# A change to a kernel

A Trainium2 kernel in Tile for eight cores. Each change is traced through the code before it is run; then its result is given, and at the end why.

## The inputs

From the reference program:

~~~python
kernel_name = 'mk_prb_d1_jaxref_r4_463ead'
~~~

The reference program's inputs, by name, type and shape, before any split over the cores:

~~~text
L0_attn_q: bfloat16 [8, 512, 256]
L0_attn_k: bfloat16 [1, 1024, 256]
L0_attn_v: bfloat16 [1, 1024, 256]
L0_attn_scale_factor: bfloat16 [1]
L0_attn_dropout_p: bfloat16 [1]
L0_ffn_Wfc_s: bfloat16 [256, 1024]
L0_ffn_bfc_s: bfloat16 [1024]
L0_ffn_Wproj_s: bfloat16 [1024, 256]
L0_ffn_bproj_s: bfloat16 [256]
L0_ffn_Wr: bfloat16 [256, 8]
L0_ffn_Wfc: bfloat16 [8, 256, 1024]
L0_ffn_bfc: bfloat16 [8, 1024]
L0_ffn_Wproj: bfloat16 [8, 1024, 256]
L0_ffn_bproj: bfloat16 [8, 256]
~~~

## The kernel

This version passes the check below.

~~~python
import concourse.bass as bass
from concourse import mybir
from concourse.libnrt import PhysicalAddress, get_dma_mask_from_physical, logical_to_physical_core_id
from concourse.masks import make_identity
BF = mybir.dt.bfloat16
F32 = mybir.dt.float32
I32 = mybir.dt.int32
U32 = mybir.dt.uint32
ACT = mybir.ActivationFunctionType
ALU = mybir.AluOpType
AX = mybir.AxisListType
P, T, D, S, HID, NE = 128, 4, 256, 1024, 1024, 8
NH = HID // P
ROWS = 512
CBS = (40, 40, 40, 28, 20, 12, 8, 0)
CB = max(CBS)
C = P + CB
OV = ROWS - P
BOOST = (16384.0, 8192.0)
SYNC = mybir.DependencyInfo(mybir.DependencyClass.Sync, mybir.DependencyReason.DATA)
def input_shard_spec():
    return {"L0_attn_q": (("core_a", "core_b", "hbm"), None, None)}
def kernel(tc, ins, outs):
    nc = tc.nc
    out = outs[0]
    q, k, v = ins["L0_attn_q"], ins["L0_attn_k"], ins["L0_attn_v"]
    xs = nc.dram_tensor("xs_disp", [NE * ROWS, D], BF)
    ys = nc.dram_tensor("ys_disp", [NE * ROWS, D], BF)
    xsv = xs[:, :].rearrange("(g r) d -> g r d", g=NE // 2)
    ysv = ys[:, :].rearrange("(g r) d -> g r d", g=NE // 2)
    def rows_a(v, g):
        return v[g, 0:2 * P].rearrange("(r s) d -> r s d", s=2)
    def rows_b(v, g):
        return v[g, 2 * P:2 * P + 2 * CBS[2 * g]]
    with (
        tc.sbuf_pool(name="cst", bufs=1) as cst,
        tc.sbuf_pool(name="wk", bufs=2) as wk,
        tc.psum_pool(name="ps", bufs=2) as ps,
    ):
        def bank(shape, dt, name, tag):
            return ps.tile(shape, dt, name=name, tag=tag)
        def after(dma, inst):
            tc.add_manual_dep(dma.ins, inst.ins.name, SYNC, reason="keeps the DMA queues short while rows are dispatched")
        with tc.manual_schedule():
            x = cst.tile([P, T, D], BF, name="x")
            qv = q[0].rearrange("(t p) d -> p t d", p=P)
            nc.sync.dma_start(out=x[:, 0:2, :], in_=qv[:, 0:2, :])
            nc.scalar.dma_start(out=x[:, 2:4, :], in_=qv[:, 2:4, :])
            wr = cst.tile([P, 2, NE], BF, name="wr")
            nc.scalar.dma_start(out=wr[:], in_=ins["L0_ffn_Wr"].rearrange("(c p) e -> p c e", p=P))
            wfs = cst.tile([P, 2, HID], BF, name="wfs")
            nc.sync.dma_start(out=wfs[:], in_=ins["L0_ffn_Wfc_s"].rearrange("(c p) h -> p c h", p=P))
            wf = [cst.tile([P, 2, HID], BF, name=f"wf{e}") for e in range(NE)]
            wp = [cst.tile([P, NH, D], BF, name=f"wp{e}") for e in range(NE)]
            def src(w, e):
                return w[e] if e < 2 else w[bass.ds(at[e], 1)].rearrange("o a b -> (o a) b")
            def load_wf(e):
                return nc.sync.dma_start(out=wf[e][:], in_=src(ins["L0_ffn_Wfc"], e).rearrange("(c p) h -> p c h", p=P))
            def load_wp(e):
                return nc.sync.dma_start(out=wp[e][:], in_=src(ins["L0_ffn_Wproj"], e).rearrange("(h p) d -> p h d", p=P))
            load_wf(0)
            zero = cst.tile([P, 3 * D], BF, name="zero")
            nc.vector.memset(zero[:], 0.0)
            wt = cst.tile([P, 512], BF, name="wt")
            nc.vector.memset(wt[:], 0.0)
            bfr = cst.tile([72, P], BF, name="bfr")
            nc.sync.dma_start(out=bfr[0:64, :], in_=ins["L0_ffn_bfc"].rearrange("e (h p) -> (e h) p", p=P))
            nc.sync.dma_start(out=bfr[64:72, :], in_=ins["L0_ffn_bfc_s"].rearrange("(h p) -> h p", p=P))
            bp9 = cst.tile([P, D], BF, name="bp9")
            nc.gpsimd.memset(bp9[:], 0.0)
            ksb = cst.tile([P, 8, D], BF, name="ksb")
            wps = cst.tile([P, NH, D], BF, name="wps")
            vsb = cst.tile([P, 8, D], BF, name="vsb")
            nc.sync.dma_start(out=wps[:], in_=ins["L0_ffn_Wproj_s"].rearrange("(h p) d -> p h d", p=P))
            nc.sync.dma_start(out=xsv[1:, 0:2 * C].rearrange("g (p i) d -> p g (i d)", i=3),
                              in_=zero[0:2 * C // 3].unsqueeze(1).broadcast_to([2 * C // 3, NE // 2 - 1, 3 * D]))
            nc.sync.dma_start(out=ksb[:], in_=k[0].rearrange("(j p) d -> p j d", p=P))
            load_wp(0)
            load_wf(1)
            load_wp(1)
            ident = cst.tile([P, P], BF, name="ident")
            make_identity(nc, ident[:])
            onesf = cst.tile([1, P], F32, name="onesf")
            nc.vector.memset(onesf[:], 1.0)
            epst = cst.tile([P, 1], F32, name="epst")
            nc.vector.memset(epst[:], 1e-5)
            warm = cst.tile([P, 1], F32, name="warm")
            nc.scalar.activation(warm[:], epst[:], ACT.Sqrt, bias=epst[:])
            ones = cst.tile([P, P], BF, name="ones")
            nc.vector.memset(ones[:], 1.0)
            neg1 = cst.tile([P, P], BF, name="neg1")
            nc.vector.memset(neg1[:], -1.0)
            upper = cst.tile([P, P], BF, name="upper")
            nc.gpsimd.memset(upper[:], 1.0)
            nc.gpsimd.affine_select(out=upper[:], in_=upper[:], pattern=[[1, P]], compare_op=ALU.is_gt,
                                    fill=0.0, base=0, channel_multiplier=-1)
            eio = cst.tile([P, NE], F32, name="eio")
            nc.gpsimd.iota(eio[:], pattern=[[1, NE]], base=0, channel_multiplier=0, allow_small_or_imprecise_dtypes=True)
            ekey = cst.tile([P, NE], F32, name="ekey")
            nc.gpsimd.iota(ekey[:], pattern=[[1, NE]], base=0, channel_multiplier=0, allow_small_or_imprecise_dtypes=True)
            nc.gpsimd.tensor_scalar(out=ekey[:], in0=ekey[:], scalar1=1.0 / 16, scalar2=None, op0=ALU.mult)
            for e in range(2):
                nc.gpsimd.memset(ekey[:, e:e + 1], BOOST[e])
            sio = cst.tile([P, C], BF, name="sio")
            nc.gpsimd.iota(sio[:], pattern=[[1, C]], base=1, channel_multiplier=0, allow_small_or_imprecise_dtypes=True)
            g9 = cst.tile([P, T, P], BF, name="g9")
            nc.gpsimd.memset(g9[:], 0.0)
            nc.gpsimd.memset(g9[:, :, 8:9], 1.0)
            nc.gpsimd.dma_start(out=bp9[0:8, :], in_=ins["L0_ffn_bproj"][:, :])
            nc.gpsimd.dma_start(out=bp9[8:9, :], in_=ins["L0_ffn_bproj_s"][:].unsqueeze(0))
            warm_ps = bank([P, 512], F32, "warm_ps", "s")
            def heat(n):
                for i in range(n):
                    nc.tensor.matmul(warm_ps[:], lhsT=wt[:, 0:P], rhs=wt[:], start=True, stop=True)
            heat(5)
            st = cst.tile([P, T, 6], F32, name="st")
            mv = cst.tile([P, T, 2], F32, name="mv")
            nr = cst.tile([P, T, 2], F32, name="nr")
            for t in range(T + 1):
                if t < T:
                    nc.vector.bn_stats(out=st[:, t, :], in_=x[:, t, :])
                if t > 0:
                    nc.vector.bn_aggr(out=mv[:, t - 1, :], in_=st[:, t - 1, :])
            sd = cst.tile([P, T], F32, name="sd")
            xT = cst.tile([P, T, 2, P], BF, name="xT")
            for g in range(2):
                pt = bank([P, 4, P], BF, "xT_ps", "tr")
                for i in range(4):
                    t, c = 2 * g + i // 2, i % 2
                    nc.tensor.transpose(pt[:, i, :], x[:, t, c * P:(c + 1) * P], ident[:])
                if g:
                    nc.scalar.activation(sd[:], mv[:, :, 1], ACT.Sqrt, bias=epst[:])
                nc.scalar.copy(xT[:, 2 * g:2 * g + 2].rearrange("p t c n -> p (t c) n"), pt[:])
            heat(2)
            rt_ps = bank([P, T + 1, NE], F32, "rt_ps", "y")
            lg_ps, cs_ps = rt_ps[:, 0:T], rt_ps[:, T]
            for c in range(2):
                nc.tensor.matmul(cs_ps, lhsT=neg1[:], rhs=wr[:, c, :], start=(c == 0), stop=(c == 1))
            for t in range(T):
                for c in range(2):
                    nc.tensor.matmul(lg_ps[:, t, :], lhsT=xT[:, t, c, :], rhs=wr[:, c, :], start=(c == 0), stop=(c == 1))
            heat(1)
            nc.scalar.activation(warm[:], epst[:], ACT.Gelu_apprx_tanh)
            mcs = cst.tile([P, T, NE], F32, name="mcs")
            lg = cst.tile([P, T, NE], F32, name="lg")
            nc.vector.reciprocal(nr[:, :, 0], sd[:])
            nc.vector.scalar_tensor_tensor(out=nr[:, :, 1], in0=mv[:, :, 0], scalar=-1.0, in1=nr[:, :, 0],
                                           op0=ALU.mult, op1=ALU.mult)
            xn = [cst.tile([P, D], BF, name=f"xn{t}") for t in range(T)]
            for t in range(T):
                (nc.gpsimd if t == 3 else nc.vector).tensor_scalar(out=xn[t][:], in0=x[:, t, :], scalar1=nr[:, t, 0:1], scalar2=nr[:, t, 1:2],
                                        op0=ALU.mult, op1=ALU.add)
            nc.vector.tensor_tensor(out=mcs[:], in0=mv[:, :, 0:1].broadcast_to([P, T, NE]),
                                    in1=cs_ps.unsqueeze(1).broadcast_to([P, T, NE]), op=ALU.mult)
            nc.vector.tensor_tensor(out=lg[:], in0=lg_ps, in1=mcs[:], op=ALU.add)
            xnT = cst.tile([P, 2, T * P], BF, name="xnT")
            pts = [bank([P, T * P], BF, "xnT_ps", "tr") for c in range(2)]
            for t in range(T):
                for c in range(2):
                    nc.tensor.transpose(pts[c][:, t * P:(t + 1) * P], xn[t][:, c * P:(c + 1) * P], ident[:])
            mx = cst.tile([P, T, 8], F32, name="mx")
            ix = cst.tile([P, T, 8], U32, name="ix")
            nc.vector.tensor_copy(xnT[:, 0, :], pts[0][:])
            nc.scalar.copy(xnT[:, 1, :], pts[1][:])
            for t in range(T):
                nc.vector.max(mx[:, t, :], lg[:, t, :])
            mm = cst.tile([P, T, NE], BF, name="mm")
            nc.vector.tensor_tensor(out=mm[:], in0=lg[:], in1=mx[:, :, 1:2].broadcast_to([P, T, NE]), op=ALU.is_ge)
            bf_ps = bank([P, 72], BF, "bf_ps", "s")
            nc.tensor.transpose(bf_ps[:], bfr[:], ident[0:72, 0:72])
            bfc = cst.tile([P, 72], F32, name="bfc")
            nc.vector.tensor_copy(bfc[:], bf_ps[:])
            for t in range(T):
                nc.vector.max_index(ix[:, t, :], mx[:, t, :], lg[:, t, :])
            ixf = cst.tile([P, T, 2], F32, name="ixf")
            nc.vector.tensor_copy(ixf[:], ix[:, :, 0:2])
            m12 = cst.tile([P, 2, T, NE], F32, name="m12")
            eiob = eio[:].unsqueeze(1).broadcast_to([P, T, NE])
            for j in range(2):
                nc.vector.tensor_tensor(out=m12[:, j], in0=eiob, in1=ixf[:, :, j:j + 1].broadcast_to([P, T, NE]), op=ALU.is_equal)
            gd = cst.tile([P, T], F32, name="gd")
            nc.vector.tensor_tensor(out=gd[:], in0=mx[:, :, 0], in1=mx[:, :, 1], op=ALU.subtract)
            nc.vector.tensor_tensor(out=gd[:], in0=gd[:], in1=nr[:, :, 0], op=ALU.mult)
            kx_ps = bank([P, 16], F32, "kx_ps", "y")
            xt_ps, bc_ps = kx_ps[:, 0:8], kx_ps[:, 8:16]
            for j in range(8):
                nc.tensor.matmul(xt_ps[:, j:j + 1], lhsT=x[0:1, j // 2, (j % 2) * P:(j % 2 + 1) * P], rhs=ones[0:1, 0:1],
                                 start=True, stop=True)
            nc.tensor.matmul(bc_ps, lhsT=onesf[:], rhs=nr[0:1, :, :].rearrange("p t s -> p (t s)"), start=True, stop=True)
            hsh = cst.tile([P, NH, T * P], BF, name="hsh")
            last = [None]
            def shared1(h):
                h_ps = bank([P, T * P], F32, "hsh_ps", "hs"[h % 2])
                for c in range(2):
                    nc.tensor.matmul(h_ps[:], lhsT=wfs[:, c, h * P:(h + 1) * P], rhs=xnT[:, c, :], start=(c == 0), stop=(c == 1))
                last[0] = nc.scalar.activation(hsh[:, h, :], h_ps[:], ACT.Gelu_apprx_tanh, bias=bfc[:, 64 + h:65 + h])
            shared1(0)
            rk_ps = bank([P, T, NE], F32, "rk_ps", "y")
            n_ps = bank([P, NE], F32, "n_ps", "tr")
            for i in range(T):
                nc.tensor.matmul(n_ps[:], lhsT=ones[:], rhs=mm[:, i, :], start=(i == 0), stop=(i == T - 1))
            for t in range(T):
                nc.tensor.matmul(rk_ps[:, t, :], lhsT=upper[:], rhs=mm[:, t, :], start=True, stop=(t == 0))
                for i in range(t):
                    nc.tensor.matmul(rk_ps[:, t, :], lhsT=ones[:], rhs=mm[:, i, :], start=False, stop=(i == t - 1))
            for h in range(1, 4):
                shared1(h)
            key = cst.tile([P, NE], F32, name="key")
            nc.vector.tensor_tensor(out=key[:], in0=n_ps[:], in1=ekey[:], op=ALU.add)
            rkm = cst.tile([P, T, NE], F32, name="rkm")
            nc.vector.scalar_tensor_tensor(out=rkm[:], in0=rk_ps[:, 0:T], scalar=1.0, in1=mm[:], op0=ALU.add, op1=ALU.mult)
            sel = cst.tile([P, T, 2 * C], BF, name="sel")
            def onehot(i):
                t, s = divmod(i, 2)
                nc.vector.tensor_scalar(out=sel[:, t, s * C:(s + 1) * C], in0=sio[:],
                                        scalar1=rkm[:, t, s:s + 1], scalar2=None, op0=ALU.is_equal)
            big = cst.tile([P, NE, NE], F32, name="big")
            nc.vector.tensor_tensor(out=big[:], in0=key[:].unsqueeze(1).broadcast_to([P, NE, NE]),
                                    in1=key[:].unsqueeze(2).broadcast_to([P, NE, NE]), op=ALU.is_gt)
            top = cst.tile([P, 8], F32, name="top")
            order = cst.tile([P, 8], U32, name="order")
            nc.vector.max(top[:], key[:])
            posn = cst.tile([P, NE], I32, name="posn")
            with nc.allow_low_precision(reason="a sum of eight zeros and ones, exact in int32"):
                nc.vector.tensor_reduce(out=posn[:], in_=big[:], axis=AX.X, op=ALU.add)
            nc.vector.max_index(order[:], top[:], key[:])
            region = cst.tile([P, NE], I32, name="region")
            ebase = cst.tile([P, NE], I32, name="ebase")
            nc.vector.tensor_scalar(out=region[:], in0=posn[:], scalar1=1, scalar2=(2 * ROWS).bit_length() - 1,
                                    op0=ALU.arith_shift_right, op1=ALU.arith_shift_left)
            onehot(0)
            nc.vector.scalar_tensor_tensor(out=ebase[:], in0=posn[:], scalar=1, in1=region[:], op0=ALU.bitwise_and, op1=ALU.bitwise_or)
            onehot(1)
            pos = cst.tile([P, T, NE], F32, name="pos")
            nc.vector.scalar_tensor_tensor(out=pos[:], in0=rk_ps[:], scalar=2.0, in1=ebase[:].unsqueeze(1).broadcast_to([P, T, NE]),
                                           op0=ALU.mult, op1=ALU.add)
            onehot(2)
            slf = cst.tile([P, 2, T], F32, name="slf")
            tmp = cst.tile([P, 2, T, NE], F32, name="tmp")
            nc.vector.tensor_tensor(out=tmp[:], in0=m12[:], in1=pos[:].unsqueeze(1).broadcast_to([P, 2, T, NE]), op=ALU.mult)
            onehot(3)
            nc.vector.tensor_reduce(out=slf[:], in_=tmp[:], axis=AX.X, op=ALU.add)
            onehot(4)
            sli = cst.tile([P, 2, T], I32, name="sli")
            nc.vector.tensor_copy(sli[:], slf[:])
            for i in range(5, 8):
                onehot(i)
            scat = []
            flag = cst.tile([P, 2], F32, name="flag")
            sent = []
            for t in range(T):
                for j in range(2):
                    i = nc.gpsimd.indirect_dma_start(out=xs[:, :], out_offset=bass.IndirectOffsetOnAxis(ap=sli[:, j, t:t + 1], axis=0),
                                                     in_=xn[t][:], in_offset=None)
                    for o in scat:
                        tc.declare_no_dep(i.ins, o.ins, reason="distinct slot rows")
                    scat.append(i)
                    if len(scat) in (5, 8):
                        sent.append(nc.gpsimd.memset(flag[:, len(sent):len(sent) + 1], 0.0))
            for h in range(4, 6):
                shared1(h)
            caps = cst.tile([P, NE], F32, name="caps")
            for p in range(NE):
                nc.vector.memset(caps[:, p:p + 1], P + CBS[p] + 0.5 + (BOOST[p] if p < 2 else 0.0))
            gs = cst.tile([P, T, 2], F32, name="gs")
            gt = cst.tile([P, T], F32, name="gt")
            nc.scalar.activation(gt[:], gd[:], ACT.Tanh, scale=0.5)
            for h in range(6, NH):
                shared1(h)
            at = [nc.values_load(order[0:1, p:p + 1], engines=[mybir.EngineType.SP], min_val=0, max_val=NE - 1) if p > 1 else p
                  for p in range(NE)]
            after(load_wf(2), last[0])
            for hf in range(2):
                r = slice(hf * NH // 2, (hf + 1) * NH // 2)
                after(nc.sync.dma_start(out=wp[2][:, r, :], in_=src(ins["L0_ffn_Wproj"], 2).rearrange("(h p) d -> p h d", p=P)[:, r, :]), sent[hf])
            xa = cst.tile([P, NE, D], BF, name="xa")
            xb = cst.tile([2 * CB, NE // 2, D], BF, name="xb")
            def load_xs(g):
                nc.sync.dma_start(out=xa[:, 2 * g:2 * g + 2, :], in_=rows_a(xsv, g))
                nc.sync.dma_start(out=xb[0:2 * CBS[2 * g], g, :], in_=rows_b(xsv, g))
            load_xs(1)
            load_wf(3)
            load_xs(2)
            load_wp(3)
            load_wf(4)
            load_xs(3)
            load_wp(4)
            for e in range(5, NE):
                load_wf(e)
                load_wp(e)
            nc.sync.dma_start(out=vsb[:], in_=v[0].rearrange("(j p) d -> p j d", p=P))
            nc.vector.tensor_scalar(out=gs[:, :, 0], in0=gt[:], scalar1=0.5, scalar2=0.5, op0=ALU.mult, op1=ALU.add)
            nc.vector.tensor_scalar(out=gs[:, :, 1], in0=gt[:], scalar1=-0.5, scalar2=0.5, op0=ALU.mult, op1=ALU.add)
            dg = cst.tile([P, T, 2, P], BF, name="dg")
            gm = cst.tile([P, 2, T, NE], F32, name="gm")
            for j in range(2):
                nc.vector.tensor_tensor(out=gm[:, j], in0=m12[:, j], in1=gs[:, :, j:j + 1].broadcast_to([P, T, NE]), op=ALU.mult)
            nc.vector.tensor_tensor(out=g9[:, :, 0:8], in0=gm[:, 0], in1=gm[:, 1], op=ALU.add)
            ks = cst.tile([P, 8, D], BF, name="ks")
            kT = cst.tile([P, 2, S], BF, name="kT")
            def kscale(j):
                nc.vector.tensor_scalar(out=ks[:, j, :], in0=ksb[:, j, :], scalar1=scl[:, j // 2, j % 2:j % 2 + 1], scalar2=None,
                                        op0=ALU.mult)
            def ktrans(i):
                hf, c = divmod(i, 2)
                pt = bank([P, 512], BF, "kT_ps", "tr")
                for j in range(4):
                    nc.tensor.transpose(pt[:, j * P:(j + 1) * P], ks[:, 4 * hf + j, c * P:(c + 1) * P], ident[:])
                nc.vector.tensor_copy(kT[:, c, hf * 512:(hf + 1) * 512], pt[:])
            att = {}
            def qk(t, hf):
                if hf == 0:
                    att[t] = []
                s_ps = bank([P, 512], F32, "s_ps", "hs"[t % 2])
                for c in range(2):
                    nc.tensor.matmul(s_ps[:], lhsT=xnT[:, c, t * P:(t + 1) * P],
                                     rhs=kT[:, c, hf * 512:(hf + 1) * 512], start=(c == 0), stop=(c == 1))
                att[t].append(s_ps)
            def smax(t):
                nm2 = wk.tile([P, 2], F32, name="nm2")
                for hf in range(2):
                    nc.vector.tensor_reduce(out=nm2[:, hf:hf + 1], in_=att[t][hf][:], axis=AX.X, op=ALU.max, negate=True)
                nmax = wk.tile([P, 1], F32, name="nmax")
                nc.vector.tensor_tensor(out=nmax[:], in0=nm2[:, 0:1], in1=nm2[:, 1:2], op=ALU.min)
                att[t].append(nmax)
            def sexp(t):
                s0, s1, nmax = att[t]
                pr = wk.tile([P, S], BF, name="pr")
                den2 = wk.tile([P, 2], F32, name="den2")
                for hf in range(2):
                    nc.scalar.activation(pr[:, hf * 512:(hf + 1) * 512], (s0, s1)[hf][:], ACT.Exp, bias=nmax[:],
                                         accum_out=den2[:, hf:hf + 1])
                att[t] = (pr, den2)
            def tp(t):
                pr, den2 = att[t]
                pT = []
                for hf in range(2):
                    pT.append(wk.tile([P, 512], BF, name=f"pT{hf}"))
                    pt = bank([P, 512], BF, "pT_ps", ("tr", "y")[hf])
                    for j in range(4):
                        nc.tensor.transpose(pt[:, j * P:(j + 1) * P], pr[:, (4 * hf + j) * P:(4 * hf + j + 1) * P], ident[:])
                    (nc.scalar.copy if (t, hf) in ((1, 0), (3, 1)) else nc.vector.tensor_copy)(pT[hf][:], pt[:])
                rden = wk.tile([P, 1], F32, name="rden")
                nc.vector.tensor_tensor(out=rden[:], in0=den2[:, 0:1], in1=den2[:, 1:2], op=ALU.add)
                nc.vector.reciprocal(rden[:], rden[:])
                att[t] = (pT, rden)
            pre = [cst.tile([P, D], F32, name=f"pre{t}") for t in range(T)]
            base = [cst.tile([P, D], F32, name=f"base{t}") for t in range(T)]
            gs2 = cst.tile([P, T, 2], F32, name="gs2")
            sli2 = cst.tile([P, 2, T], I32, name="sli2")
            def by_expert():
                w = cst.tile([P, T], F32, name="w")
                dif = cst.tile([P, 2, T], F32, name="dif")
                sl2 = cst.tile([P, 2, T], F32, name="sl2")
                at12 = cst.tile([P, 2, T], F32, name="at12")
                nc.vector.tensor_tensor(out=tmp[:], in0=m12[:], in1=posn[:].unsqueeze(1).unsqueeze(1).broadcast_to([P, 2, T, NE]), op=ALU.mult)
                nc.vector.tensor_reduce(out=at12[:], in_=tmp[:], axis=AX.X, op=ALU.add)
                nc.vector.tensor_tensor(out=w[:], in0=at12[:, 0], in1=at12[:, 1], op=ALU.is_gt)
                nc.vector.tensor_tensor(out=dif[:, 0], in0=slf[:, 1], in1=slf[:, 0], op=ALU.subtract)
                nc.vector.tensor_tensor(out=dif[:, 1], in0=gs[:, :, 1], in1=gs[:, :, 0], op=ALU.subtract)
                nc.vector.tensor_tensor(out=dif[:], in0=dif[:], in1=w[:].unsqueeze(1).broadcast_to([P, 2, T]), op=ALU.mult)
                for j in range(2):
                    op = (ALU.add, ALU.subtract)[j]
                    nc.vector.tensor_tensor(out=sl2[:, j], in0=slf[:, j], in1=dif[:, 0], op=op)
                    nc.vector.tensor_tensor(out=gs2[:, :, j], in0=gs[:, :, j], in1=dif[:, 1], op=op)
                nc.vector.tensor_copy(sli2[:], sl2[:])
            def diag(t):
                for j in range(2):
                    nc.vector.tensor_scalar(out=dg[:, t, j, :], in0=ident[:], scalar1=gs2[:, t, j:j + 1], scalar2=None, op0=ALU.mult)
            def pv(t, dst, acc):
                pT, rden = att[t]
                o_ps = bank([P, D], F32, "o_ps", "tr")
                for j in range(8):
                    nc.tensor.matmul(o_ps[:], lhsT=pT[j // 4][:, j % 4 * P:(j % 4 + 1) * P], rhs=vsb[:, j, :], start=(j == 0), stop=(j == 7))
                nc.vector.scalar_tensor_tensor(out=dst[:], in0=o_ps[:], scalar=rden[:], in1=acc, op0=ALU.mult, op1=ALU.add)
            gT = cst.tile([P, T * P], BF, name="gT")
            fps = {}
            def shared2(t, lo=0, hi=NH + 1):
                if lo == 0:
                    fps[t] = bank([P, D], F32, "f_ps", "y")
                for h in range(lo, hi):
                    if h < NH:
                        a, b = hsh[:, h, t * P:(t + 1) * P], wps[:, h, :]
                    else:
                        a, b = gT[:, t * P:(t + 1) * P], bp9[:]
                    nc.tensor.matmul(fps[t][:], lhsT=a, rhs=b, start=(h == 0), stop=(h == NH))
                if hi == NH + 1:
                    nc.vector.tensor_tensor(out=base[t][:], in0=fps[t][:], in1=x[:, t, :], op=ALU.add)
            def addrows(t):
                fps[t] = bank([P, D], F32, "f_ps", "yhsh"[t])
                for j in range(2):
                    nc.tensor.matmul(fps[t][:], lhsT=dg[:, t, j, :], rhs=gat[t][j][:], start=(j == 0), stop=(j == 1))
            def dispatch0():
                xe[0] = wk.tile([P, 2, 2 * C], BF, name="xe")
                for c in range(2):
                    pt = bank([P, 2 * C], F32, "xd_ps", "tr")
                    for t in range(T):
                        nc.tensor.matmul(pt[:], lhsT=xn[t][:, c * P:(c + 1) * P], rhs=sel[:, t, :], start=(t == 0), stop=(t == T - 1))
                    (nc.vector.tensor_copy, nc.scalar.copy)[c](xe[0][:, c, :], pt[:])
            xe, hs, yt, yps, y_of = {}, {}, {}, {}, {}
            dispatch0()
            bc = cst.tile([P, T, 2], F32, name="bc")
            nc.vector.tensor_copy(bc[:].rearrange("p t s -> p (t s)"), bc_ps)
            scl = cst.tile([P, T, 2], F32, name="scl")
            nc.vector.tensor_tensor(out=scl[:], in0=xt_ps.rearrange("p (t c) -> p t c", c=2),
                                    in1=bc[:, :, 0:1].broadcast_to([P, T, 2]), op=ALU.mult)
            nc.vector.tensor_tensor(out=scl[:], in0=scl[:], in1=bc[:, :, 1:2].broadcast_to([P, T, 2]), op=ALU.add)
            gT_ps = bank([P, T * P], BF, "gT_ps", "y")
            for t in range(T):
                nc.tensor.transpose(gT_ps[:, t * P:(t + 1) * P], g9[:, t, :], ident[:])
            nc.vector.tensor_copy(gT[:], gT_ps[:])
            def xpose(g):
                pt = bank([P, 2, 2 * C], BF, "xe_ps", "tr")
                cb = CBS[2 * g]
                for c in range(2):
                    for s in range(2):
                        nc.tensor.transpose(pt[:, c, s * P:(s + 1) * P], xa[:, 2 * g + s, c * P:(c + 1) * P], ident[:])
                    nc.tensor.transpose(pt[:, c, 2 * P:2 * P + 2 * cb], xb[0:2 * cb, g, c * P:(c + 1) * P], ident[0:2 * cb, 0:2 * cb])
                xe[g] = wk.tile([P, 2, 2 * C], BF, name="xe")
                xv = xe[g][:].rearrange("p c (s n) -> p c s n", s=2)
                for s in range(2):
                    nc.vector.tensor_copy(xv[:, :, s, 0:P], pt[:, :, s * P:(s + 1) * P])
                    m = CBS[2 * g + s]
                    if m:
                        nc.vector.tensor_copy(xv[:, :, s, P:P + m], pt[:, :, 2 * P:2 * P + 2 * m].rearrange("p c (r s) -> p c r s", s=2)[:, :, :, s])
            bfq = cst.tile([P, NE - 2, NH], F32, name="bfq")
            def bias_order():
                oq = cst.tile([P, NE - 2, NE], F32, name="oq")
                nc.vector.tensor_tensor(out=oq[:], in0=posn[:].unsqueeze(1).broadcast_to([P, NE - 2, NE]),
                                        in1=eio[:, 2:].unsqueeze(2).broadcast_to([P, NE - 2, NE]), op=ALU.is_equal)
                bq = cst.tile([P, NE - 2, NH, NE], F32, name="bq")
                nc.vector.tensor_tensor(out=bq[:], in0=bfc[:, 0:64].rearrange("p (e h) -> p h e", h=NH).unsqueeze(1).broadcast_to([P, NE - 2, NH, NE]),
                                        in1=oq[:].unsqueeze(2).broadcast_to([P, NE - 2, NH, NE]), op=ALU.mult)
                nc.vector.tensor_reduce(out=bfq[:], in_=bq[:], axis=AX.X, op=ALU.add)
            def mm1(e, h):
                g, s = divmod(e, 2)
                if h == 0:
                    hs[e] = wk.tile([P, NH, C], BF, name="hs")
                h_ps = bank([P, C], F32, "h_ps", ("h", "tr" if e == NE - 1 else "s")[h // 2 % 2])
                m = P + CBS[e]
                for c in range(2):
                    nc.tensor.matmul(h_ps[:, 0:m], lhsT=wf[e][:, c, h * P:(h + 1) * P], rhs=xe[g][:, c, s * C:s * C + m],
                                     start=(c == 0), stop=(c == 1))
                nc.scalar.activation(hs[e][:, h, 0:m], h_ps[:, 0:m], ACT.Gelu_apprx_tanh,
                                     bias=bfc[:, e * 8 + h:e * 8 + h + 1] if e < 2 else bfq[:, e - 2, h:h + 1])
            plan = [(range(0, 6), ()), (range(6, 12), ()), (range(12, 16), ()),
                    ((), (0, 1)), ((), (2, 3)), ((), (4, 5)), ((), (6,)), ((), (7,))]
            plan_6 = [((), ()), ((), ()), (range(16), ()), ((), range(8)), ((), ()), ((), ()), ((), ()), ((), ())]
            plan_last = [((), (0, 1)), ((), (2, 3)), ((), (4,)), ((), (5,)), ((), (6,)), ((), (7,)), ((), ()), ((), ())]
            gat = [[cst.tile([P, D], BF, name=f"gat{t}{j}") for j in range(2)] for t in range(T)]
            early = []
            def gather(t, j):
                return nc.gpsimd.indirect_dma_start(out=gat[t][j][:], out_offset=None, in_=ys[:, :],
                                                    in_offset=bass.IndirectOffsetOnAxis(ap=sli2[:, j, t:t + 1], axis=0))
            def store(dst, src):
                i = nc.sync.dma_start(out=dst, in_=src)
                for o in early:
                    tc.declare_no_dep(i.ins, o.ins, reason="rows of other experts")
            def mm2(e, i):
                g, s = divmod(e, 2)
                m, mg = CBS[e], CBS[2 * g]
                alone = g == NE // 2 - 1
                if i == 0:
                    yps[e] = [None, None]
                    if m and (s == 0 or alone):
                        yt[g] = wk.tile([P, 2, 2 * CB], BF, name="yt")
                        if CBS[2 * g + 1] < mg and not alone:
                            nc.gpsimd.memset(yt[g][:], 0.0)
                b, a = {NE - 1: plan_last, NE - 2: plan_6}.get(e, plan)[i]
                if b and yps[e][0] is None:
                    yps[e][0] = bank([P, 2, CB], F32, "yb_ps", "y")
                if a and yps[e][1] is None:
                    yps[e][1] = bank([P, D], F32, "ya_ps", "y")
                for n in b:
                    c, h = divmod(n, NH)
                    nc.tensor.matmul(yps[e][0][:, c, 0:m], lhsT=wp[e][:, h, c * P:(c + 1) * P], rhs=hs[e][:, h, P:P + m],
                                     start=(h == 0), stop=(h == NH - 1))
                for h in a:
                    nc.tensor.matmul(yps[e][1][:], lhsT=hs[e][:, h, 0:P], rhs=wp[e][:, h, :], start=(h == 0), stop=(h == NH - 1))
                if b and b[-1] == 15 and alone:
                    nc.vector.tensor_copy(yt[g][:, :, 0:m], yps[e][0][:, :, 0:m])
                elif b and b[-1] == 15:
                    nc.vector.tensor_copy(yt[g][:, :, 0:2 * m].rearrange("p c (r s) -> p c r s", s=2)[:, :, :, s], yps[e][0][:, :, 0:m])
                if 7 in a:
                    ya = wk.tile([P, D], BF, name="ya", bufs=8)
                    nc.vector.tensor_copy(ya[:], yps[e][1][:])
                    store(rows_a(ysv, g)[:, s, :], ya[:])
                if i == (3 if e == NE - 2 else 6) and m and (s or alone):
                    n = m if alone else 2 * mg
                    yr_ps = bank([n, D], BF, "yr_ps", "tr")
                    for c in range(2):
                        nc.tensor.transpose(yr_ps[:, c * P:(c + 1) * P], yt[g][:, c, 0:n], ident[:])
                    yb = wk.tile([2 * CB, D], BF, name="yb", bufs=4)
                    nc.vector.tensor_copy(yb[0:n], yr_ps[:])
                    dst = rows_b(ysv, g)
                    if alone:
                        dst = dst.rearrange("(r s) d -> r s d", s=2)[:, s, :]
                    store(dst, yb[0:n])
            novi = cst.tile([P, 1], I32, name="novi")
            late = cst.tile([P, 8], U32, name="late")
            def overflow(n):
                oio = cst.tile([P, OV], F32, name="oio")
                nc.gpsimd.iota(oio[:], pattern=[[1, OV]], base=P + 1, channel_multiplier=0, allow_small_or_imprecise_dtypes=True)
                yov = ys[:, :].rearrange("(g r s) d -> g s r d", s=2, r=ROWS)
                with tc.For_i(0, n) as i:
                    p = nc.values_load(late[0:1, bass.ds(i, 1)], min_val=0, max_val=NE - 1)
                    e = nc.values_load(order[0:1, bass.ds(p, 1)], min_val=0, max_val=NE - 1)
                    wfo = wk.tile([P, 2, HID], BF, name="wfo", bufs=1)
                    nc.sync.dma_start(out=wfo[:], in_=ins["L0_ffn_Wfc"][bass.ds(e, 1)].rearrange("o (c p) h -> p (o c) h", p=P))
                    wpo = wk.tile([P, NH, D], BF, name="wpo", bufs=1)
                    nc.sync.dma_start(out=wpo[:], in_=ins["L0_ffn_Wproj"][bass.ds(e, 1)].rearrange("o (h p) d -> p (o h) d", p=P))
                    bo = wk.tile([P, NH], F32, name="bo", bufs=1)
                    nc.vector.tensor_copy(bo[:], bfc[:, bass.ds(e * 8, NH)])
                    ro = wk.tile([P, T, 1], F32, name="ro", bufs=1)
                    nc.vector.tensor_copy(ro[:], rkm[:, :, bass.ds(e, 1)])
                    so = wk.tile([P, T, OV], BF, name="so", bufs=1)
                    for t in range(T):
                        nc.vector.tensor_scalar(out=so[:, t, :], in0=oio[:], scalar1=ro[:, t, :], scalar2=None, op0=ALU.is_equal)
                    xo = wk.tile([P, 2, OV], BF, name="xo", bufs=1)
                    for c in range(2):
                        pt = bank([P, OV], F32, "xo_ps", "tr")
                        for t in range(T):
                            nc.tensor.matmul(pt[:], lhsT=xn[t][:, c * P:(c + 1) * P], rhs=so[:, t, :], start=(t == 0), stop=(t == T - 1))
                        nc.vector.tensor_copy(xo[:, c, :], pt[:])
                    ho = wk.tile([P, NH, OV], BF, name="ho", bufs=1)
                    for h in range(NH):
                        h_ps = bank([P, OV], F32, "ho_ps", "hs"[h % 2])
                        for c in range(2):
                            nc.tensor.matmul(h_ps[:], lhsT=wfo[:, c, h * P:(h + 1) * P], rhs=xo[:, c, :], start=(c == 0), stop=(c == 1))
                        nc.scalar.activation(ho[:, h, :], h_ps[:], ACT.Gelu_apprx_tanh, bias=bo[:, h:h + 1])
                    for lo in range(0, OV, P):
                        m = min(P, OV - lo)
                        y_ps = bank([P, D], F32, "yo_ps", "tr")
                        for h in range(NH):
                            nc.tensor.matmul(y_ps[0:m, :], lhsT=ho[:, h, lo:lo + m], rhs=wpo[:, h, :], start=(h == 0), stop=(h == NH - 1))
                        yo = wk.tile([P, D], BF, name="yo")
                        nc.vector.tensor_copy(yo[0:m, :], y_ps[0:m, :])
                        nc.sync.dma_start(out=yov[bass.ds(p // 2, 1), bass.ds(p % 2, 1), P + lo:P + lo + m, :].rearrange("o a r d -> (o a r) d"), in_=yo[0:m, :])
            def overflowing():
                ov = cst.tile([P, 8], F32, name="ov")
                nc.vector.tensor_tensor(out=ov[:], in0=top[:], in1=caps[:], op=ALU.is_gt)
                nov = cst.tile([P, 1], F32, name="nov")
                nc.vector.tensor_reduce(out=nov[:], in_=ov[:], axis=AX.X, op=ALU.add)
                nc.vector.scalar_tensor_tensor(out=ov[:], in0=eio[:], scalar=1.0, in1=ov[:], op0=ALU.add, op1=ALU.mult)
                otop = cst.tile([P, 8], F32, name="otop")
                nc.vector.max(otop[:], ov[:])
                nc.vector.max_index(late[:], otop[:], ov[:])
                nc.vector.tensor_copy(novi[:], nov[:])
            for e in range(NE + 1):
                if e == 0:
                    shared2(0, 0, 2)
                if e == 2:
                    for i in range(3):
                        mm2(1, i)
                for i in range(8):
                    if e < NE:
                        mm1(e, i)
                    if e > 0 and (e != 2 or i > 2):
                        mm2(e - 1, i)
                    if i == 4 and e in (3, 5):
                        xpose((e + 1) // 2)
                    if e == 0:
                        kscale(i)
                        if i > 1:
                            shared2(0, i, i + 1)
                    if e == 1 and i < T:
                        ktrans(i)
                    if e == 1 and i == T:
                        overflowing()
                    if e == 3 and i == 0:
                        by_expert()
                    if e == 4 and i < T:
                        diag(i)
                if e == NE - 1:
                    early += [gather(0, 0), gather(1, 0)]
                if e == 0:
                    shared2(0, NH)
                if e == 1:
                    qk(0, 0)
                    qk(0, 1)
                    smax(0)
                    sexp(0)
                    bias_order()
                    shared2(1)
                    n = nc.values_load(novi[0:1, 0:1], min_val=0, max_val=NE)
                    with tc.If(n > 0):
                        overflow(n)
                    shared2(2)
                    xpose(1)
                    tp(0)
            for t, j in ((0, 1), (1, 1), (2, 0), (2, 1), (3, 0), (3, 1)):
                gather(t, j)
            fin = [cst.tile([P, D], BF, name=f"fin{t}") for t in range(T)]
            every = [cst.tile([P, 8, D], BF, name=f"every{t}") for t in range(T)]
            def finish(t):
                nc.vector.tensor_tensor(out=fin[t][:], in0=pre[t][:], in1=fps[t][:], op=ALU.add)
            qk(1, 0)
            qk(1, 1)
            smax(1)
            sexp(1)
            qk(2, 0)
            qk(2, 1)
            smax(2)
            pv(0, pre[0], base[0][:])
            shared2(3, 0, 4)
            qk(3, 0)
            qk(3, 1)
            smax(3)
            tp(1)
            sexp(2)
            shared2(3, 4)
            pv(1, pre[1], base[1][:])
            addrows(0)
            finish(0)
            tp(2)
            sexp(3)
            addrows(1)
            finish(1)
            pv(2, pre[2], base[2][:])
            tp(3)
            addrows(2)
            finish(2)
            addrows(3)
            nc.vector.tensor_tensor(out=pre[3][:], in0=fps[3][:], in1=base[3][:], op=ALU.add)
            pv(3, fin[3], pre[3][:])
        ov = out.rearrange("r (t p) d -> t p r d", p=P)
        with tc.collective(replica_groups=[list(range(8))], shared_outs=[e[:] for e in every], sems=T) as cc:
            for arm in tc.SwitchCoreId([mybir.EngineType.Pool, mybir.EngineType.SP], n=128):
                me = arm.logical % 8
                if me:
                    tgt = logical_to_physical_core_id(arm.logical - me, arm.node_id_4)
                    pa = PhysicalAddress.from_phys(tgt, node_id=arm.node_id_4)
                    mask = get_dma_mask_from_physical(int(arm) % 128, tgt)
                    for t in range(T):
                        cc.remote_dma(every[t][:, me, :], fin[t][:], remote_sem=cc.sems[t], pid=pa.pnc,
                                      routing_id=pa.rid, dma_engine_mask=mask)
                else:
                    cc.wait_entry_barrier(synchronizes=[e[:] for e in every])
                    src = [logical_to_physical_core_id(arm.logical + s, arm.node_id_4) for s in range(1, 8)]
                    inc = sum(bin(get_dma_mask_from_physical(s, int(arm) % 128)).count("1") for s in src)
                    for t in range(T):
                        nc.sync.dma_start(out=ov[t][:, 0, :], in_=fin[t][:])
                        cc.wait_inc(cc.sems[t], inc, acquire=[every[t][:]])
                        nc.sync.dma_start(out=ov[t][:, 1:8, :], in_=every[t][:, 1:8, :])
~~~

## The check

Each version is built for the chip and then run in the instruction-level simulator with its race detector on. The run must end, and the outputs must be finite and agree with the reference within bounds. A version can fail by a data race, a semaphore race, a deadlock, NaN or inf, wrong values, a read of memory that it has not written, or a refusal by the build. The simulator fills memory that was never written with NaN and refuses most reads of bytes that still belong to an earlier tile. Tile gives a tile its slot at its first write; tiles of one tag take their slots in the order in which the code first writes them, while other ready work may be reordered; a deadlock over slots is found when the kernel is built.

## Change 1, to the kernel above

~~~diff
--- before.py
+++ after.py
@@ -58,14 +58,14 @@
                 return nc.sync.dma_start(out=wf[e][:], in_=src(ins["L0_ffn_Wfc"], e).rearrange("(c p) h -> p c h", p=P))
             def load_wp(e):
                 return nc.sync.dma_start(out=wp[e][:], in_=src(ins["L0_ffn_Wproj"], e).rearrange("(h p) d -> p h d", p=P))
+            bfr = cst.tile([72, P], BF, name="bfr")
+            nc.sync.dma_start(out=bfr[0:64, :], in_=ins["L0_ffn_bfc"].rearrange("e (h p) -> (e h) p", p=P))
+            nc.sync.dma_start(out=bfr[64:72, :], in_=ins["L0_ffn_bfc_s"].rearrange("(h p) -> h p", p=P))
             load_wf(0)
             zero = cst.tile([P, 3 * D], BF, name="zero")
             nc.vector.memset(zero[:], 0.0)
             wt = cst.tile([P, 512], BF, name="wt")
             nc.vector.memset(wt[:], 0.0)
-            bfr = cst.tile([72, P], BF, name="bfr")
-            nc.sync.dma_start(out=bfr[0:64, :], in_=ins["L0_ffn_bfc"].rearrange("e (h p) -> (e h) p", p=P))
-            nc.sync.dma_start(out=bfr[64:72, :], in_=ins["L0_ffn_bfc_s"].rearrange("(h p) -> h p", p=P))
             bp9 = cst.tile([P, D], BF, name="bp9")
             nc.gpsimd.memset(bp9[:], 0.0)
             ksb = cst.tile([P, 8, D], BF, name="ksb")
@@ -104,32 +104,51 @@
             sio = cst.tile([P, C], BF, name="sio")
             nc.gpsimd.iota(sio[:], pattern=[[1, C]], base=1, channel_multiplier=0, allow_small_or_imprecise_dtypes=True)
             g9 = cst.tile([P, T, P], BF, name="g9")
-            nc.gpsimd.memset(g9[:], 0.0)
-            nc.gpsimd.memset(g9[:, :, 8:9], 1.0)
-            nc.gpsimd.dma_start(out=bp9[0:8, :], in_=ins["L0_ffn_bproj"][:, :])
-            nc.gpsimd.dma_start(out=bp9[8:9, :], in_=ins["L0_ffn_bproj_s"][:].unsqueeze(0))
             warm_ps = bank([P, 512], F32, "warm_ps", "s")
             def heat(n):
                 for i in range(n):
                     nc.tensor.matmul(warm_ps[:], lhsT=wt[:, 0:P], rhs=wt[:], start=True, stop=True)
-            heat(5)
+            heat(4)
             st = cst.tile([P, T, 6], F32, name="st")
             mv = cst.tile([P, T, 2], F32, name="mv")
             nr = cst.tile([P, T, 2], F32, name="nr")
-            for t in range(T + 1):
-                if t < T:
-                    nc.vector.bn_stats(out=st[:, t, :], in_=x[:, t, :])
-                if t > 0:
-                    nc.vector.bn_aggr(out=mv[:, t - 1, :], in_=st[:, t - 1, :])
+            xn = [cst.tile([P, D], BF, name=f"xn{t}") for t in range(T)]
+            def stats(t):
+                nc.vector.bn_stats(out=st[:, t, :], in_=x[:, t, :])
+            def aggr(t):
+                nc.vector.bn_aggr(out=mv[:, t, :], in_=st[:, t, :])
             sd = cst.tile([P, T], F32, name="sd")
+            def std(r):
+                nc.scalar.activation(sd[:, r], mv[:, r, 1], ACT.Sqrt, bias=epst[:])
+            def rstd(r):
+                nc.vector.reciprocal(nr[:, r, 0], sd[:, r])
+            def shift(r):
+                nc.vector.scalar_tensor_tensor(out=nr[:, r, 1], in0=mv[:, r, 0], scalar=-1.0, in1=nr[:, r, 0],
+                                               op0=ALU.mult, op1=ALU.mult)
+            def norm(t):
+                (nc.gpsimd if t == 3 else nc.vector).tensor_scalar(out=xn[t][:], in0=x[:, t, :], scalar1=nr[:, t, 0:1],
+                                                                   scalar2=nr[:, t, 1:2], op0=ALU.mult, op1=ALU.add)
+            stats(0)
+            stats(1)
+            aggr(0)
+            aggr(1)
+            stats(2)
+            stats(3)
+            rstd(slice(0, 2))
+            aggr(2)
+            shift(slice(0, 2))
+            aggr(3)
+            norm(0)
+            norm(1)
+            rstd(slice(2, 4))
+            shift(slice(2, 4))
             xT = cst.tile([P, T, 2, P], BF, name="xT")
             for g in range(2):
                 pt = bank([P, 4, P], BF, "xT_ps", "tr")
                 for i in range(4):
                     t, c = 2 * g + i // 2, i % 2
                     nc.tensor.transpose(pt[:, i, :], x[:, t, c * P:(c + 1) * P], ident[:])
-                if g:
-                    nc.scalar.activation(sd[:], mv[:, :, 1], ACT.Sqrt, bias=epst[:])
+                std(slice(2 * g, 2 * g + 2))
                 nc.scalar.copy(xT[:, 2 * g:2 * g + 2].rearrange("p t c n -> p (t c) n"), pt[:])
             heat(2)
             rt_ps = bank([P, T + 1, NE], F32, "rt_ps", "y")
@@ -139,17 +158,15 @@
             for t in range(T):
                 for c in range(2):
                     nc.tensor.matmul(lg_ps[:, t, :], lhsT=xT[:, t, c, :], rhs=wr[:, c, :], start=(c == 0), stop=(c == 1))
-            heat(1)
             nc.scalar.activation(warm[:], epst[:], ACT.Gelu_apprx_tanh)
+            norm(2)
+            norm(3)
+            nc.gpsimd.memset(g9[:], 0.0)
+            nc.gpsimd.memset(g9[:, :, 8:9], 1.0)
+            nc.gpsimd.dma_start(out=bp9[0:8, :], in_=ins["L0_ffn_bproj"][:, :])
+            nc.gpsimd.dma_start(out=bp9[8:9, :], in_=ins["L0_ffn_bproj_s"][:].unsqueeze(0))
             mcs = cst.tile([P, T, NE], F32, name="mcs")
             lg = cst.tile([P, T, NE], F32, name="lg")
-            nc.vector.reciprocal(nr[:, :, 0], sd[:])
-            nc.vector.scalar_tensor_tensor(out=nr[:, :, 1], in0=mv[:, :, 0], scalar=-1.0, in1=nr[:, :, 0],
-                                           op0=ALU.mult, op1=ALU.mult)
-            xn = [cst.tile([P, D], BF, name=f"xn{t}") for t in range(T)]
-            for t in range(T):
-                (nc.gpsimd if t == 3 else nc.vector).tensor_scalar(out=xn[t][:], in0=x[:, t, :], scalar1=nr[:, t, 0:1], scalar2=nr[:, t, 1:2],
-                                        op0=ALU.mult, op1=ALU.add)
             nc.vector.tensor_tensor(out=mcs[:], in0=mv[:, :, 0:1].broadcast_to([P, T, NE]),
                                     in1=cs_ps.unsqueeze(1).broadcast_to([P, T, NE]), op=ALU.mult)
             nc.vector.tensor_tensor(out=lg[:], in0=lg_ps, in1=mcs[:], op=ALU.add)
@@ -166,10 +183,7 @@
                 nc.vector.max(mx[:, t, :], lg[:, t, :])
             mm = cst.tile([P, T, NE], BF, name="mm")
             nc.vector.tensor_tensor(out=mm[:], in0=lg[:], in1=mx[:, :, 1:2].broadcast_to([P, T, NE]), op=ALU.is_ge)
-            bf_ps = bank([P, 72], BF, "bf_ps", "s")
-            nc.tensor.transpose(bf_ps[:], bfr[:], ident[0:72, 0:72])
             bfc = cst.tile([P, 72], F32, name="bfc")
-            nc.vector.tensor_copy(bfc[:], bf_ps[:])
             for t in range(T):
                 nc.vector.max_index(ix[:, t, :], mx[:, t, :], lg[:, t, :])
             ixf = cst.tile([P, T, 2], F32, name="ixf")
@@ -181,12 +195,6 @@
             gd = cst.tile([P, T], F32, name="gd")
             nc.vector.tensor_tensor(out=gd[:], in0=mx[:, :, 0], in1=mx[:, :, 1], op=ALU.subtract)
             nc.vector.tensor_tensor(out=gd[:], in0=gd[:], in1=nr[:, :, 0], op=ALU.mult)
-            kx_ps = bank([P, 16], F32, "kx_ps", "y")
-            xt_ps, bc_ps = kx_ps[:, 0:8], kx_ps[:, 8:16]
-            for j in range(8):
-                nc.tensor.matmul(xt_ps[:, j:j + 1], lhsT=x[0:1, j // 2, (j % 2) * P:(j % 2 + 1) * P], rhs=ones[0:1, 0:1],
-                                 start=True, stop=True)
-            nc.tensor.matmul(bc_ps, lhsT=onesf[:], rhs=nr[0:1, :, :].rearrange("p t s -> p (t s)"), start=True, stop=True)
             hsh = cst.tile([P, NH, T * P], BF, name="hsh")
             last = [None]
             def shared1(h):
@@ -194,6 +202,9 @@
                 for c in range(2):
                     nc.tensor.matmul(h_ps[:], lhsT=wfs[:, c, h * P:(h + 1) * P], rhs=xnT[:, c, :], start=(c == 0), stop=(c == 1))
                 last[0] = nc.scalar.activation(hsh[:, h, :], h_ps[:], ACT.Gelu_apprx_tanh, bias=bfc[:, 64 + h:65 + h])
+            bf_ps = bank([P, 72], BF, "bf_ps", "s")
+            nc.tensor.transpose(bf_ps[:], bfr[:], ident[0:72, 0:72])
+            nc.vector.tensor_copy(bfc[:], bf_ps[:])
             shared1(0)
             rk_ps = bank([P, T, NE], F32, "rk_ps", "y")
             n_ps = bank([P, NE], F32, "n_ps", "tr")
@@ -205,6 +216,12 @@
                     nc.tensor.matmul(rk_ps[:, t, :], lhsT=ones[:], rhs=mm[:, i, :], start=False, stop=(i == t - 1))
             for h in range(1, 4):
                 shared1(h)
+            kx_ps = bank([P, 16], F32, "kx_ps", "y")
+            xt_ps, bc_ps = kx_ps[:, 0:8], kx_ps[:, 8:16]
+            for j in range(8):
+                nc.tensor.matmul(xt_ps[:, j:j + 1], lhsT=x[0:1, j // 2, (j % 2) * P:(j % 2 + 1) * P], rhs=ones[0:1, 0:1],
+                                 start=True, stop=True)
+            nc.tensor.matmul(bc_ps, lhsT=onesf[:], rhs=nr[0:1, :, :].rearrange("p t s -> p (t s)"), start=True, stop=True)
             key = cst.tile([P, NE], F32, name="key")
             nc.vector.tensor_tensor(out=key[:], in0=n_ps[:], in1=ekey[:], op=ALU.add)
             rkm = cst.tile([P, T, NE], F32, name="rkm")
~~~

### Trace

1. The diff, hunk by hunk.
- Hunk 1 moves the `bfr` tile and its two loads on the SP queue ahead of `load_wf(0)`.
- Hunk 2 takes the `g9` memsets and `bp9` loads out of the Pool stream and changes `heat(5)` to `heat(4)`. It also replaces the statistics loop with helpers `stats`, `aggr`, `std`, `rstd`, `shift` and `norm`, which touch `st`, `mv`, `sd`, `nr` and `xn`. The one Sqrt activation under `if g:` becomes a two-column `std(...)` per g.
- Hunk 3 drops `heat(1)` and puts `norm(2)`, `norm(3)`, the `g9` memsets and the `bp9` loads after the Gelu warm-up. It removes the old reciprocal, shift and `xn` block.
- Hunks 4 and 6 move the `bf_ps` transpose (tag "s") and its copy to `bfc` just ahead of `shared1(0)`.
- Hunks 5 and 7 move `kx_ps` (tag "y") and its nine matmuls from before `shared1(0)` to after `shared1(3)`.

2. `bfr`. Two DMAs write rows 0:64 and 64:72, all 72 rows. The transpose `nc.tensor.transpose(bf_ps[:], bfr[:], ident[0:72, 0:72])` comes much later in the text, and Tile's dependency on both DMAs covers it. Earlier placement on the SP queue only changes timing. That hunk is harmless.

3. `bfc`. Is it read before it is written? Its readers are `shared1` (columns 64 to 71), `bias_order` and `mm1`. The new copy `nc.vector.tensor_copy(bfc[:], bf_ps[:])` stands directly before `shared1(0)`, the first reader. The `def shared1` above it only defines. The write precedes every read.

4. Tag "s" with two slots. The first writes run `warm_ps`, `bf_ps`, then `hsh_ps` for h = 1, which needs the slot of `warm_ps`. The last use of `warm_ps` is `heat(2)`, ahead of that point, so removing `heat(1)` only ends its life sooner. For h = 3, `hsh_ps` takes the slot of `bf_ps`, whose last reader is the copy to `bfc`, already issued. No cycle forms.

5. Tag "y" with two slots. Before, the order was `rt_ps`, `kx_ps`, `rk_ps`, `gT_ps`; now it is `rt_ps`, `rk_ps`, `kx_ps`, `gT_ps`.
- `kx_ps` takes the slot of `rt_ps`, whose last readers are the `mcs` and `lg` instructions on Vector, and both precede it.
- `gT_ps` takes the slot of `rk_ps`, read last by `pos`, well before `dispatch0()`.
- The next "y" tile is `f_ps` in `shared2(0, 0, 2)`, which takes the slot of `kx_ps`. Its readers are `bc` and the first `scl` instruction, both above the transposes into `gT_ps`.
Every release precedes the write that needs it.

6. `kx_ps` operands. The broadcast matmul reads `nr[0:1, :, :]`, eight fp32 values, with `onesf` as the stationary operand. All columns of `nr` are named by `rstd` and `shift` with slices 0:2 and 2:4, so coverage is complete in extent. Whether those values are sound depends on `sd`, taken up below.

7. `g9` and `bp9` on Pool. `nc.gpsimd.memset(bp9[:], 0.0)` stays early and the loads follow it as writers of rows 0:8 and 8:9. Their first reader is `shared2(0, NH)` in the expert loop. `g9` columns 0:8 are written again later by the `gm` sum, and the transposes into `gT_ps` come after. Both moved groups still stand before their readers.

8. `xn`. The tiles are now made before the helpers. `norm(0)` and `norm(1)` are called before the xT loop, and `norm(2)` and `norm(3)` after the router matmuls. The readers, the transposes into `pts`, come after all four. The t = 3 instruction goes to Pool with SBUF operands only, so Pool's lack of PSUM access is not engaged.

9. `st` and `mv`. `stats(0)` and `stats(1)` precede `aggr(0)` and `aggr(1)`; `stats(2)`, `stats(3)` precede `aggr(2)`, `aggr(3)`. `shift(slice(0, 2))` reads `mv[:, 0:2, 0]` after `aggr(1)`. `shift(slice(2, 4))` reads columns 2 and 3 after `aggr(3)`. All of these have their writer ahead of them.

10. `sd`. Who writes `sd[:, 0:2]` before `rstd(slice(0, 2))` reads it? `rstd` is `nc.vector.reciprocal(nr[:, r, 0], sd[:, r])`. The only writer of `sd` in the new code is `std`, which is `nc.scalar.activation(sd[:, r], mv[:, r, 1], ACT.Sqrt, bias=epst[:])`. It is called only as `std(slice(2 * g, 2 * g + 2))` inside `for g in range(2)`, below the whole Vector run. The calls execute in this order: stats 0, stats 1, aggr 0, aggr 1, stats 2, stats 3, rstd 0:2, aggr 2, shift 0:2, aggr 3, norm 0, norm 1, rstd 2:4, shift 2:4. Only then comes g = 0 with std 0:2 and g = 1 with std 2:4.

11. Could the dependency still run from `std` to `rstd`, since they sit on different engines? Tile derives RAW, WAR and WAW edges from the access history as each instruction is traced. When the reciprocal is traced, `sd` has no earlier write, so no RAW edge to the Sqrt exists. When `std` is traced, it is a write after an earlier read, so the edge goes the wrong way: the Sqrt waits for the reciprocal. No manual dependency on these instructions is printed, and `after` serves only the weight loads. The order is therefore fixed: read first, write afterwards.

12. What does the first reciprocal see? `sd` is `cst.tile([P, T], F32, name="sd")`, under its own name in a pool with `bufs=1`, and nothing before fills it. Its bytes are unwritten at that moment, whatever the timing, because `std` is held behind the read. The memory holds NaN there, or has not yet been given to `sd` at all, as a slot comes only with the first write. Columns 2:4 repeat the fault at `rstd(slice(2, 4))`.

13. If such a read went through, NaN would pass into `nr`, `xn` and everything after, so E would follow. It would come second to the read itself.

14. Is a deadlock possible instead? `std` waits on the reciprocal, and the reciprocal waits on nothing from `std`. No cycle of instructions appears.

15. Weighing. The moved `bfr`, `bfc`, `kx_ps`, `g9` and `bp9` hold up. The fault is `rstd(slice(0, 2))`, a Vector read of `sd` ahead of its only writer in traced order, certain on every schedule. The forecast is a failure by a read of never-written memory, with NaN downstream as the less likely label and a builder refusal of the unplaced tile a smaller possibility.

Verdict before the run: it reads memory that it has not written, or goes out of bounds (chance of passing: 3 in 100).

### Result

The version read memory that it had not written, or went out of bounds.

~~~text
concourse.bass_interp.WorkerFailure: Worker process crashed during simulation: 1 (exit code 1), 2 (exit code 1), 3 (exit code 1), 4 (exit code 1), 5 (exit code 1), 6 (exit code 1), 7 (exit code 1), 8 (exit code 1)
Worker 1 raised RuntimeError: Attempt to read data for sbuf tensor sd_187 (id: 50) accessed memory that's uninitialized
(The other workers' errors are in this exception's `raised`, and on stderr.)
~~~

## Trying a fix

Step 10 of the trace found this fault: the message's `sd_187`, uninitialized on all eight workers, is the tile `sd` read by `rstd(slice(0, 2))`. Each half needs its `std` between its `aggr` calls and its `rstd`, so the calls move out of the `g` loop.

~~~diff
--- before.py
+++ after.py
@@ -135,4 +135,5 @@
             stats(2)
             stats(3)
+            std(slice(0, 2))
             rstd(slice(0, 2))
             aggr(2)
@@ -141,4 +142,5 @@
             norm(0)
             norm(1)
+            std(slice(2, 4))
             rstd(slice(2, 4))
             shift(slice(2, 4))
@@ -149,5 +151,4 @@
                     t, c = 2 * g + i // 2, i % 2
                     nc.tensor.transpose(pt[:, i, :], x[:, t, c * P:(c + 1) * P], ident[:])
-                std(slice(2 * g, 2 * g + 2))
                 nc.scalar.copy(xT[:, 2 * g:2 * g + 2].rearrange("p t c n -> p (t c) n"), pt[:])
             heat(2)
~~~

Each half of `sd` is written once, from `mv` columns already aggregated, before its reciprocal reads it. Both Sqrt instructions now precede the two `xT` copies on ScalarE; they wait only for `aggr` and `epst`, so no cycle forms. No tile or byte is added. The moved `kx_ps`, `bf_ps`, `g9` and `bp9` keep writers before readers. A second fault hidden behind the first remains a small risk. Chance of passing: 93 in 100.

The patched version passed the check.

The run confirms the order: with each `std` traced ahead of its `rstd`, the check passes; the patched version was not run on a chip. The patch cures the fault and keeps the split statistics. It gives up having the first `xT` copy ahead of the second Sqrt on ScalarE. The `rstd`, `shift` and early `norm` calls could instead follow the `g` loop. "uninitialized on all eight workers" says more than the message shows: eight workers crashed, but only Worker 1's error is printed.

## Why change 1 failed

The deciding rule comes from how Tile builds dependencies: edges follow traced order, so a read takes a RAW edge only from writes traced before it. In the first passing kernel `nc.vector.reciprocal(nr[:, :, 0], sd[:])` stood after the xT loop with its Sqrt, which protected it.

A chip would be harmed too: by the code the reciprocal would take leftover SBUF contents as the standard deviation and scale `xn` by them (not run).

The trace in hindsight. Step 3's list of the readers of `bfc` is incomplete: the copy into `bo` in `overflow` reads it too. Step 8 likewise names only the transposes as readers of `xn`, which the row dispatch, `dispatch0` and `overflow` also read. All of these come later in the text, so both conclusions stand. Steps 10 and 11 decided it, and they hold. The result settles some doubts. Step 12 left open whether the bytes were unwritten or `sd` had no place yet; the message shows a named SBUF tensor whose memory is uninitialized. Step 13's NaN did not come first, and the builder refusal held possible in step 15 did not occur, since the version reached simulation. Step 14's absence of a cycle agrees with that. The patched version passed, so the first fault hid no second one that the check finds, which bears out step 15 on the moved `bfr`, `bfc`, `kx_ps`, `g9` and `bp9` taken together.

To carry over. When a block is split into helpers and the calls are interleaved across engines under Tile, list for each tile, and for each part of it that is written separately, the traced position of its first write and first read. A reader called above the first writer of the bytes that it reads gets no dependency on that writer and becomes an instruction that the writer waits for.
